# A change to a kernel

A Trainium2 kernel in Tile for eight cores. Each change is traced through the code before it is run; then its result is given, and at the end why.

## The inputs

From the reference program:

~~~python
kernel_name = 'mk_early_fusion_d1_tok_img768_r4_cf69c9'
~~~

The reference program's inputs, by name, type and shape, before any split over the cores:

~~~text
x: bfloat16 [128, 3, 224, 224]
txt: bfloat16 [128, 77, 192]
L0_tok_W: bfloat16 [192, 768]
L0_tok_b: bfloat16 [192]
L0_tok_pos: bfloat16 [1, 196, 192]
L0_attn_theta: bfloat16 [96]
L0_attn_W_combine: bfloat16 [192, 96]
L0_ffn_router_w: bfloat16 [192, 4]
L0_ffn_router_b: bfloat16 [4]
L0_ffn_w1: bfloat16 [4, 192, 192]
L0_ffn_b1: bfloat16 [4, 192]
L0_ffn_w2: bfloat16 [4, 192, 192]
L0_ffn_b2: bfloat16 [4, 192]
~~~

## The kernel

This version passes the check below.

~~~python
import math
import numpy as np
from concourse import bass, mybir
from concourse.libnrt import CoreAddress, get_fabric, logical_to_physical_core_id
BF = mybir.dt.bfloat16
F32 = mybir.dt.float32
I32 = mybir.dt.int32
ALU = mybir.AluOpType
ACTF = mybir.ActivationFunctionType
PE = mybir.EngineType.PE
POOL = mybir.EngineType.Pool
SP = mybir.EngineType.SP
ACT = mybir.EngineType.Activation
NI = 16
GI = 4
NG = NI // GI
NT = 2 * GI + 1
S = 274
SP_ = 278
RO, T0, T1 = 0, 18, 146
TOFF = (T0, T1)
HST = 2 * S
STR = 4 * HST + SP_
BW = STR // 5
RND = 12582912.0
TWO_PI = 6.283185
BIG = 1.0e30
PIECES = [(g_, tuple(range(GI)), 0, NT) for g_ in range(NG - 1)] + [(NG - 1, (0, 1, 2), 0, 6), (NG - 1, (3, 4), 6, NT)]
def input_shard_spec():
    b = ("core_a", "core_b", "hbm")
    return {"x": (b, None, None, None), "txt": (b, None, None)}
def _route(arm):
    tgt = arm.logical - arm.logical % 8
    phys = logical_to_physical_core_id(tgt % 128, arm.node_id_4)
    dst = CoreAddress.from_physical(phys)
    mask = get_fabric().get_dma_mask(arm.pa.rid, int(arm.pa.se_id), dst.rid, int(dst.se_id))
    return dst.pnc, dst.rid, mask
def _arm_of(arm, r):
    base = arm.logical - arm.logical % 8
    return [a for a in (type(arm)(k, n=128) for k in range(128)) if a.logical == base + r][0]
def kernel(tc, ins, outs):
    nc = tc.nc
    out = outs[0]
    x, txt = ins["x"], ins["txt"]
    v, s, g, t = nc.vector, nc.scalar, nc.gpsimd, nc.tensor
    from contextlib import ExitStack
    es = ExitStack()
    with es:
        P = lambda name, bufs, **k: es.enter_context(tc.tile_pool(name=name, bufs=bufs, **k))
        cp = P("const", 1)
        xp = P("xp", 6)
        hp = P("hp", 2)
        vp = P("vp", 2)
        wk = P("wk", 2)
        ep = P("ep", 2)
        fp = P("fp", 1)
        dp = P("dram", 1, space=bass.MemoryType.DRAM)
        pss = P("pss", 2, space=bass.MemoryType.PSUM)
        psm = P("psm", 2, space=bass.MemoryType.PSUM)
        def mtile(shape, dt=F32):
            return psm.tile(shape, dt, name="m", tag="m")
        def stile():
            return pss.tile([128, 3, 512], F32, name="sc", tag="sc")
        rv = [dp.tile([7, len(im), 273, 192], BF, name=f"rv{c}") for c, (gi, im, k0, k1) in enumerate(PIECES)]
        wnat = cp.tile([128, 2, 768], BF, name="wnat")
        W = ins["L0_tok_W"]
        nc.sync.dma_start(out=wnat[:, 0, :], in_=W[0:128, :])
        nc.sync.dma_start(out=wnat[0:64, 1, :], in_=W[128:192, :])
        def inline(name, arr):
            tb = nc.inline_tensor(np.ascontiguousarray(arr.astype(np.float32)))
            tl = cp.tile(list(arr.shape), BF, name=name)
            g.dma_start(out=tl[:], in_=tb[:])
            return tl
        ident = inline("ident", np.eye(128))
        sel = np.zeros((128, GI, 128))
        for b in range(GI):
            for j in range(4):
                for i in range(17):
                    sel[32 * b + i, b, 32 * j + i] = 1
        sel = inline("sel", sel)
        bd = np.zeros((128, 3, 4, 9))
        for j in range(4):
            bd[32 * j:32 * j + 32, :, j, :] = 1
        bd = inline("bd", bd.reshape(128, 108))
        mk = np.zeros((96, 4))
        for p in range(96):
            mk[p, (p // 8) % 4] = 1
        mkr = inline("mkr", np.repeat(mk, 32, axis=1).reshape(96, 4, 32))
        mkt = nc.inline_tensor(np.ascontiguousarray(mk.astype(np.float32)))
        mask4 = cp.tile([96, 4], F32, name="mask4")
        halfpi = cp.tile([128, 1], F32, name="halfpi")
        v.memset(halfpi[:], math.pi / 2)
        xts, hG = {}, {}
        def load_txt(gi):
            hg = hp.tile([128, NT, 192], BF, name="hg", bufs=3)
            g.memset(hg[:, 8, :], 0.0)
            for b in range(GI):
                nc.sync.dma_start(out=hg[32 * b:32 * b + 17, 8, :], in_=txt[gi * GI + b, 60:77, :])
            for b in range(GI):
                nc.sync.dma_start(out=hg[98:128, 2 * b:2 * b + 2, :], in_=txt[gi * GI + b, 0:60, :].rearrange("(p j) d -> p j d", j=2))
            hG[gi] = hg
        def load_img(im):
            xt = xp.tile([96, 3137], BF, name="xt")
            src = x[im].rearrange("c (h p) w -> c p h w", p=16)
            for c in range(3):
                nc.sync.dma_start(out=xt[16 * c:16 * c + 16, 1:3137].rearrange("p (h w) -> p h w", h=14), in_=src[c])
            for c in range(3):
                nc.sync.dma_start(out=xt[48 + 16 * c:64 + 16 * c, 0:3136].rearrange("p (h w) -> p h w", h=14), in_=src[c])
            xts[im] = xt
        warm = cp.tile([128, 512], BF, name="warm")
        v.memset(warm[:], 0.0)
        wps = mtile([128, 512])
        for _ in range(12):
            t.matmul(wps[:], warm[:, 0:128], warm[:], start=True, stop=True)
        load_img(0)
        posb = cp.tile([98, 2, 192], F32, name="posb")
        pos_t = cp.tile([98, 2, 192], BF, name="pos_t")
        nc.sync.dma_start(out=pos_t[:], in_=ins["L0_tok_pos"][0].rearrange("(p j) d -> p j d", j=2))
        b_t = cp.tile([98, 192], BF, name="b_t")
        nc.sync.dma_start(out=b_t[:], in_=ins["L0_tok_b"][None, :].broadcast_to([98, 192]))
        th = cp.tile([128, 96], BF, name="th")
        nc.sync.dma_start(out=th[:], in_=ins["L0_attn_theta"][None, :].broadcast_to([128, 96]))
        load_txt(0)
        nc.sync.dma_start(out=mask4[:], in_=mkt[:])
        for im in range(1, GI):
            load_img(im)
        wcn = cp.tile([128, 2, 96], BF, name="wcn")
        nc.sync.dma_start(out=wcn[:, 0, :], in_=ins["L0_attn_W_combine"][0:128, :])
        nc.sync.dma_start(out=wcn[0:64, 1, :], in_=ins["L0_attn_W_combine"][128:192, :])
        wp = cp.tile([128, 2, 8, 2, 48], BF, name="wp")
        for k, n in ((0, 128), (1, 64)):
            for par in range(2):
                v.tensor_copy(wp[0:n, k, :, par, :], wnat[0:n, k, :].rearrange("h (q m r) -> h r m q", m=8, r=2)[:, par])
        wt = cp.tile([96, 8, 192], BF, name="wt")
        for mh in range(2):
            for k, n, o in ((0, 128, 0), (1, 64, 128)):
                ps = mtile([96, 4, n], BF)
                for m in range(4):
                    t.transpose(ps[:, m, :], wp[0:n, k, 4 * mh + m, :, :].rearrange("h r q -> h (r q)"), ident[0:n, 0:n])
                v.tensor_copy(wt[:, 4 * mh:4 * mh + 4, o:o + n], ps[:])
        v.tensor_tensor(posb[:], pos_t[:], b_t[:, None, :].broadcast_to([98, 2, 192]), op=ALU.add)
        def reduce_turns(u, f, tmp):
            v.tensor_scalar(tmp, u, 0.25, RND, op0=ALU.add, op1=ALU.add)
            v.scalar_tensor_tensor(f, tmp, RND, u, op0=ALU.subtract, op1=ALU.subtract, reverse1=True)
        ct = cp.tile([128, 96], BF, name="ct")
        thu = cp.tile([128, 96], F32, name="thu")
        thw = cp.tile([128, 96], F32, name="thw")
        thf = cp.tile([128, 96], F32, name="thf")
        rwa = cp.tile([128, 4], BF, name="rwa")
        rwb = cp.tile([128, 4], BF, name="rwb")
        rb = cp.tile([128, 4], BF, name="rb")
        w1a = cp.tile([128, 4, 192], BF, name="w1a")
        w1b = cp.tile([128, 4, 192], BF, name="w1b")
        w2c = cp.tile([128, 6, 192], BF, name="w2c")
        b2a = cp.tile([128, 192], BF, name="b2a")
        wcT = cp.tile([96, 192], BF, name="wcT")
        atRs = [cp.tile([128, 96], BF, name=f"atR{i}") for i in range(2)]
        dpads = [cp.tile([128, NT, 128], BF, name=f"dpad{i}") for i in range(2)]
        zps = [cp.tile([128, NT, 256], BF, name=f"zp{i}") for i in range(2)]
        def load_consts():
            w1 = ins["L0_ffn_w1"]
            g.memset(rwb[64:128], 0.0)
            g.memset(w1b[64:128], 0.0)
            g.memset(w1b[64:68], -BIG)
            g.memset(b2a[:], 0.0)
            for i in range(2):
                g.memset(atRs[i][:], 0.0)
                g.memset(dpads[i][:], 0.0)
                g.memset(zps[i][:, :, 192:256], 0.0)
            nc.sync.dma_start(out=rwa[:], in_=ins["L0_ffn_router_w"][0:128, :])
            nc.sync.dma_start(out=rwb[0:64], in_=ins["L0_ffn_router_w"][128:192, :])
            nc.sync.dma_start(out=rb[:], in_=ins["L0_ffn_router_b"][None, :].broadcast_to([128, 4]))
            nc.sync.dma_start(out=w1a[:], in_=w1[:, 0:128, :].rearrange("e k h -> k e h"))
            nc.sync.dma_start(out=w1b[0:64], in_=w1[:, 128:192, :].rearrange("e k h -> k e h"))
            for e in range(4):
                nc.sync.dma_start(out=w1b[64 + e:65 + e, e, :], in_=ins["L0_ffn_b1"][e:e + 1, :])
            nc.sync.dma_start(out=w2c[:], in_=ins["L0_ffn_w2"].rearrange("e h d -> (e h) d").rearrange("(c k) d -> k c d", k=128))
            nc.sync.dma_start(out=b2a[64:68, :], in_=ins["L0_ffn_b2"][:, :])
        def wc_prep():
            ps = mtile([96, 192], BF)
            t.transpose(ps[:, 0:128], wcn[:, 0, :], ident[:])
            t.transpose(ps[:, 128:192], wcn[0:64, 1, :], ident[0:64, 0:64])
            v.tensor_copy(wcT[:], ps[:])
        def bn(st, src, k):
            v.bn_stats(st[:, k, :], src[:, k, :])
        def ln_stats(st, a0, a1):
            n = a1 - a0
            mvt = wk.tile([128, 6, NT], F32, name="mv", tag="mv", bufs=3)
            mean, var, y, a, d, rs = (mvt[:, i, 0:n] for i in range(6))
            st = st[:, a0:a1]
            me, mo = st[:, :, 1], st[:, :, 4]
            v.tensor_tensor(d, me, mo, op=ALU.subtract)
            v.tensor_tensor(var, st[:, :, 2], st[:, :, 5], op=ALU.add)
            v.scalar_tensor_tensor(d, d, 0.25, d, op0=ALU.mult, op1=ALU.mult)
            v.tensor_scalar(var, var, 1.0 / 192, 1e-5, op0=ALU.mult, op1=ALU.add)
            v.tensor_tensor(var, var, d, op=ALU.add)
            v.tensor_tensor(mean, me, mo, op=ALU.add)
            v.tensor_single_scalar(y.bitcast(I32), var.bitcast(I32), 1, op=ALU.logical_shift_right)
            v.tensor_scalar_mul(mean, mean, 0.5)
            v.tensor_scalar(y.bitcast(I32), y.bitcast(I32), -1.0, float(0x5F3759DF), op0=ALU.mult, op1=ALU.add)
            for _ in range(2):
                v.scalar_tensor_tensor(a, y, -0.5, y, op0=ALU.mult, op1=ALU.mult)
                v.tensor_tensor(a, a, var, op=ALU.mult)
                v.scalar_tensor_tensor(y, a, 1.5, y, op0=ALU.add, op1=ALU.mult)
            return mean, y, rs
        VG, ST = {}, {}
        def start_group(gi):
            va = vp.tile([128, NT, 12, 9], BF, name="va")
            g.memset(va[:, :, :, 8:9], 1.0)
            qq = vp.tile([128, NT, 128], BF, name="qq")
            g.memset(qq[:, :, 96:128], 0.0)
            qT = vp.tile([96, GI, SP_], BF, name="qT")
            g.memset(qT[:, :, S:SP_], 0.0)
            qM = vp.tile([96, GI, 4, SP_], BF, name="qM")
            qR = vp.tile([96, GI, 128], BF, name="qR")
            vb = vp.tile([128, GI, 108], BF, name="vb")
            VG[gi] = (va, qq, qT, qM, qR, vb)
            ST[gi] = wk.tile([128, NT, 6], F32, name="sta", tag="sta")
        def embed(im):
            gi, b = im // GI, im % GI
            xt, hg = xts[im], hG[gi]
            ps = mtile([98, 2, 192])
            for j in range(2):
                for m in range(8):
                    c0 = 1 + 2 * m + 16 * j
                    t.matmul(ps[:, j, :], xt[0:96, c0:c0 + 32 * 97 + 1:32], wt[:, m, :], start=(m == 0), stop=(m == 7))
            v.tensor_tensor(hg[0:98, 2 * b:2 * b + 2, :], ps[:], posb[:], op=ALU.add)
            bn(ST[gi], hg, 2 * b)
            bn(ST[gi], hg, 2 * b + 1)
        def ln_cos_a(gi, a0, a1):
            hg = hG[gi]
            mean, y, rs = ln_stats(ST[gi], a0, a1)
            n = a1 - a0
            v.tensor_scalar_mul(rs, y, 1.0 / (2 * math.pi))
            u = wk.tile([128, NT, 96], F32, name="u", bufs=1)
            w = wk.tile([128, NT, 96], F32, name="w", bufs=1)
            for k in range(n):
                v.tensor_scalar(u[:, k, :], hg[:, a0 + k, 0:96], mean[:, k:k + 1], rs[:, k:k + 1], op0=ALU.subtract, op1=ALU.mult)
            f = wk.tile([128, NT, 96], F32, name="f", bufs=1)
            reduce_turns(u[:, 0:n], f[:, 0:n], w[:, 0:n])
            return f
        def ln_cos_b(gi, a0, a1, f):
            n = a1 - a0
            va, qq = VG[gi][:2]
            c = wk.tile([128, NT, 96], BF, name="c", bufs=1)
            s.activation(c[:, 0:n], f[:, 0:n], ACTF.Sin, bias=halfpi[:], scale=TWO_PI)
            v.tensor_tensor(qq[:, a0:a1, 0:96], c[:, 0:n], ct[:, None, :].broadcast_to([128, n, 96]), op=ALU.mult)
            g.tensor_copy(va[:, a0:a1, :, 0:8], qq[:, a0:a1, 0:96].rearrange("p n (h d) -> p n h d", d=8))
        def prep_vb(gi):
            va, vb = VG[gi][0], VG[gi][5]
            ps = mtile([128, GI, 108])
            for b in range(GI):
                t.matmul(ps[:, b, :], sel[:, b, :], va[:, 8, :, :].rearrange("p h d -> p (h d)"), start=True, stop=True, skip_group_check=True)
            v.tensor_tensor(vb[:], ps[:], bd[:, None, :].broadcast_to([128, GI, 108]), op=ALU.mult)
        def prep(gi, b0, n, eng):
            va, qq, qT, qM, qR, vb = VG[gi]
            ps = mtile([128, n, SP_], BF)
            for i in range(n):
                b = b0 + i
                for k, o, w_, idn in ((8, RO, 18, ident[:, 32 * b:32 * b + 18]), (2 * b, T0, 128, ident[:]), (2 * b + 1, T1, 128, ident[:])):
                    t.transpose(ps[:, i, o:o + w_], qq[:, k, :], idn)
            v.tensor_copy(qT[:, b0:b0 + n, 0:S], ps[0:96, :, 0:S])
            eng.tensor_tensor(qR[:, b0:b0 + n].rearrange("p n (j k) -> p n j k", j=4), qT[:, b0:b0 + n, None, 0:32].broadcast_to([96, n, 4, 32]), mkr[:, None].broadcast_to([96, n, 4, 32]), op=ALU.mult)
            for j in range(4):
                eng.tensor_scalar_mul(qM[:, b0:b0 + n, j, :], qT[:, b0:b0 + n], mask4[:, j:j + 1])
        def scores(im, k, E):
            gi, b = im // GI, im % GI
            va, qq, qT, qM, qR, vb = VG[gi]
            sc = stile()
            lo, hi = BW * k, BW * (k + 1)
            segs = []
            for j in range(4):
                for tt in range(2):
                    a0 = HST * j + S * tt
                    segs.append((a0, a0 + S, j, tt))
            segs.append((4 * HST, STR, None, None))
            for a0, a1, j, tt in segs:
                a, e = max(lo, a0), min(hi, a1)
                if a >= e:
                    continue
                for gr in range(3):
                    rows = slice(32 * gr, 32 * gr + 32)
                    if j is None:
                        w_ = qR[rows, b, :]
                    else:
                        w_ = qM[rows, b, j, TOFF[tt]:TOFF[tt] + 128]
                    t.matmul(sc[:, gr, a - lo:e - lo], w_, qT[rows, b, a - a0:e - a0], start=True, stop=True, skip_group_check=True)
            s.activation(E[:, :, lo:hi], sc[:, :, 0:BW], ACTF.Exp, scale=1.0 / math.sqrt(8.0))
        def pv_mm(im, E, pv, si):
            gi, b = im // GI, im % GI
            va, vb = VG[gi][0], VG[gi][5]
            so = (T0, T1, RO)[si]
            for gr in range(3):
                t.matmul(pv[:, si, 36 * gr:36 * gr + 36], E[:, gr, 4 * HST + so:4 * HST + so + 128], vb[:, b, 36 * gr:36 * gr + 36], start=(si == 0 and gr == 0), stop=False, skip_group_check=True)
                for j in range(4):
                    hd = 4 * gr + j
                    for tt in range(2):
                        o = HST * j + S * tt + so
                        t.matmul(pv[:, si, 9 * hd:9 * hd + 9], E[:, gr, o:o + 128], va[:, 2 * b + tt, hd, :], start=False, stop=(si == 2 and gr == 2 and j == 3 and tt == 1), skip_group_check=True)
        def tail_thunks(im, E, h2, atR, st2):
            gi, b = im // GI, im % GI
            box = {}
            def a():
                box["pv"] = mtile([128, 3, 108])
                pv_mm(im, E, box["pv"], 0)
            def a2():
                pv_mm(im, E, box["pv"], 1)
            def a3():
                pv = box["pv"]
                pv_mm(im, E, pv, 2)
                pvh = pv[:].rearrange("p s (h d) -> p s h d", d=9)
                rc = wk.tile([128, 3, 12], F32, name="rc")
                v.reciprocal(rc[:], pvh[:, :, :, 8])
                at = wk.tile([128, 2, 96], BF, name="at")
                v.tensor_tensor(at[:].rearrange("p s (h d) -> p s h d", d=8), pvh[:, 0:2, :, 0:8], rc[:, 0:2, :, None].broadcast_to([128, 2, 12, 8]), op=ALU.mult)
                v.tensor_tensor(atR[32 * b:32 * b + 17].rearrange("p (h d) -> p h d", d=8), pvh[0:17, 2, :, 0:8], rc[0:17, 2, :, None].broadcast_to([17, 12, 8]), op=ALU.mult)
                box["at"] = at
            def c():
                ps = mtile([96, 2, 128], BF)
                for j in range(2):
                    t.transpose(ps[:, j, :], box["at"][:, j, :], ident[:])
                aT = wk.tile([96, 2, 128], BF, name="aT")
                v.tensor_copy(aT[:], ps[:])
                box["aT"] = aT
            def d():
                ps = mtile([128, 2, 192])
                for j in range(2):
                    t.matmul(ps[:, j, :], box["aT"][:, j, :], wcT[:], start=True, stop=True, skip_group_check=True)
                v.tensor_tensor(h2[:, 2 * b:2 * b + 2, :], ps[:], hG[gi][:, 2 * b:2 * b + 2, :], op=ALU.add)
                bn(st2, h2, 2 * b)
                bn(st2, h2, 2 * b + 1)
            return [a, a2, a3, c, d]
        def attn_rem(gi, h2, atR, st2):
            ps = mtile([96, 128], BF)
            t.transpose(ps[:], atR[:], ident[:])
            aT = wk.tile([96, 128], BF, name="aTr")
            v.tensor_copy(aT[:], ps[:])
            ps = mtile([128, 192])
            t.matmul(ps[:], aT[:], wcT[:], start=True, stop=True)
            v.tensor_tensor(h2[:, 8, :], ps[:], hG[gi][:, 8, :], op=ALU.add)
            bn(st2, h2, 8)
        def ffn_thunks(pi, h2, st2):
            gi, ims, a0, a1 = PIECES[pi]
            n = a1 - a0
            z = zps[pi % 2]
            dpad = dpads[pi % 2]
            box = {}
            pre, mid, post = [], [], []
            def p0():
                mean, y, rs = ln_stats(st2, a0, a1)
                for k in range(n):
                    v.tensor_scalar(z[:, k, 0:192], h2[:, a0 + k, :], mean[:, k:k + 1], y[:, k:k + 1], op0=ALU.subtract, op1=ALU.mult)
                hz = fp.tile([128, NT, 192], BF, name="hz", bufs=2)
                g.tensor_tensor(hz[:, 0:n], h2[:, a0:a1], z[:, 0:n, 0:192], op=ALU.add)
                box["hz"] = hz
                box["za"] = fp.tile([128, NT, 128], BF, name="za", bufs=2)
                box["zb"] = fp.tile([128, NT, 128], BF, name="zb", bufs=2)
            pre.append(p0)
            def ptr(k0, m, which):
                def f():
                    ps = mtile([128, 8, 128], BF)
                    for k in range(m):
                        t.transpose(ps[:, k, :], z[:, k0 + k, 128 * which:128 * which + 128], ident[:])
                    dst = box["zb"] if which else box["za"]
                    v.tensor_copy(dst[:, k0:k0 + m, :], ps[:, 0:m, :])
                return f
            for which in range(2):
                for k0 in range(0, n, 5):
                    pre.append(ptr(k0, min(5, n - k0), which))
            def router():
                za, zb = box["za"], box["zb"]
                lp = mtile([128, NT, 4])
                for k in range(n):
                    t.matmul(lp[:, k, :], za[:, k, :], rwa[:], start=True, stop=False, skip_group_check=True)
                    t.matmul(lp[:, k, :], zb[:, k, :], rwb[:], start=False, stop=True, skip_group_check=True)
                lgt = fp.tile([128, NT, 4], F32, name="lg")
                lg = lgt[:, 0:n]
                v.tensor_tensor(lg, lp[:, 0:n], rb[:, None, :].broadcast_to([128, n, 4]), op=ALU.add)
                mx = fp.tile([128, NT], F32, name="mx")
                v.tensor_reduce(mx[:, 0:n], lg, axis=mybir.AxisListType.X, op=ALU.max)
                get = fp.tile([128, NT, 4], F32, name="ge")
                ge = get[:, 0:n]
                v.tensor_tensor(ge, lg, mx[:, 0:n, None].broadcast_to([128, n, 4]), op=ALU.is_ge)
                v.tensor_copy(dpad[:, 0:n, 64:65], ge[:, :, 0:1])
                for e in range(1, 4):
                    v.tensor_tensor(dpad[:, 0:n, 64 + e:65 + e], ge[:, :, e - 1:e], ge[:, :, e:e + 1], op=ALU.is_lt)
                    if e < 3:
                        v.tensor_tensor(ge[:, :, e:e + 1], ge[:, :, e - 1:e], ge[:, :, e:e + 1], op=ALU.max)
            pre.append(router)
            def onehot(k0, m):
                def f():
                    ps = mtile([128, 8, 128], BF)
                    for k in range(m):
                        t.transpose(ps[:, k, :], dpad[:, k0 + k, :], ident[:])
                    v.tensor_copy(box["zb"][64:68, k0:k0 + m, :], ps[64:68, 0:m, :])
                return f
            for k0 in range(0, n, 5):
                pre.append(onehot(k0, min(5, n - k0)))
            w1af = w1a[:].rearrange("p e h -> p (e h)")
            w1bf = w1b[:].rearrange("p e h -> p (e h)")
            def f1(c):
                def f():
                    if c == 0:
                        box["gT"] = fp.tile([128, 6, NT * 128], BF, name="gT")
                    zaf = box["za"][:].rearrange("p n k -> p (n k)")
                    zbf = box["zb"][:].rearrange("p n k -> p (n k)")
                    sc = stile()
                    scf = sc[:].rearrange("p a b -> p (a b)")
                    N = 128 * n
                    for zf, wf, st_ in ((zaf, w1af, True), (zbf, w1bf, False)):
                        for o in range(0, N, 512):
                            e = min(o + 512, N)
                            t.matmul(scf[:, o:e], wf[:, 128 * c:128 * c + 128], zf[:, o:e], start=st_, stop=not st_, skip_group_check=True)
                    s.activation(box["gT"][:, c, 0:N], scf[:, 0:N], ACTF.Gelu)
                return f
            for c in range(6):
                mid.append(f1(c))
            def f2(k0, m):
                def f():
                    if k0 == 0:
                        box["og"] = fp.tile([128, NT, 192], BF, name="og", bufs=2)
                    gT, og = box["gT"], box["og"]
                    ps = mtile([128, 2, 192])
                    for k in range(m):
                        for c in range(6):
                            t.matmul(ps[:, k, :], gT[:, c, 128 * (k0 + k):128 * (k0 + k) + 128], w2c[:, c, :], start=(c == 0), stop=False, skip_group_check=True)
                        t.matmul(ps[:, k, :], box["zb"][:, k0 + k, :], b2a[:], start=False, stop=True, skip_group_check=True)
                    v.tensor_tensor(og[:, k0:k0 + m, :], ps[:, 0:m, :], box["hz"][:, k0:k0 + m, :], op=ALU.add)
                return f
            for k0 in range(0, n, 2):
                post.append(f2(k0, min(2, n - k0)))
            post.append(lambda: send(pi, box["og"]))
            return pre, mid, post
        es.enter_context(tc.manual_schedule(engines={mybir.EngineType.Activation, PE}))
        cc = es.enter_context(tc.collective(replica_groups=[list(range(8))], shared_outs=[r[:] for r in rv], sems=len(PIECES)))
        state = {"entry": True}
        def send(pi, og):
            gi, ims, a0, a1 = PIECES[pi]
            ni = len(ims)
            nmain = a1 - a0 - (1 if a1 == NT else 0)
            rem = a1 == NT
            for arm in tc.SwitchCoreId([POOL, SP], n=128):
                r = arm.logical % 8
                if r == 0:
                    if pi == 0:
                        cc.wait_entry_barrier(synchronizes=[rv[0][:]])
                    parts = [(out, GI * gi)]
                    kw = None
                    put = lambda d, s_: nc.sync.dma_start(out=d, in_=s_)
                    base = lambda b: out[GI * gi + b]
                else:
                    pid, rid, mask = _route(arm)
                    kw = dict(remote_sem=cc.sems[pi], pid=pid, routing_id=rid, dma_engine_mask=mask)
                    put = lambda d, s_: cc.remote_dma(d, s_, **kw)
                b0 = a0 // 2
                nb = nmain // 2
                if r == 0:
                    dm = out[GI * gi + b0:GI * gi + b0 + nb, 0:256, :]
                else:
                    dm = rv[pi][r - 1][0:nb, 0:256, :]
                put(dm.rearrange("b (p j) d -> p b j d", j=2), og[:, 0:nmain, :].rearrange("p (b j) d -> p b j d", j=2))
                if rem:
                    for b in range(GI):
                        if r == 0:
                            dr = out[GI * gi + b, 256:273, :]
                        elif nb == GI:
                            dr = rv[pi][r - 1][b, 256:273, :]
                        else:
                            dr = rv[pi][r - 1][nb, 17 * b:17 * b + 17, :]
                        put(dr, og[32 * b:32 * b + 17, nmain, :])
        def recv(pi):
            gi, ims, a0, a1 = PIECES[pi]
            rem = a1 == NT
            nb = (a1 - a0) // 2
            for arm in tc.SwitchCoreId([POOL, SP], n=128):
                if arm.logical % 8 != 0:
                    continue
                tot = 0
                for q in range(1, 8):
                    tot += bin(_route(_arm_of(arm, q))[2]).count("1")
                cc.wait_inc(cc.sems[pi], tot * (1 + (GI if rem else 0)), acquire=[rv[pi][:]])
                for q in range(7):
                    i0 = (q + 1) * NI + GI * gi
                    if nb == GI:
                        nc.sync.dma_start(out=out[i0:i0 + GI].rearrange("b (p j) d -> (b p) (j d)", p=91), in_=rv[pi][q].rearrange("b (p j) d -> (b p) (j d)", p=91))
                        continue
                    nc.sync.dma_start(out=out[i0 + a0 // 2:i0 + a0 // 2 + nb, 0:256, :], in_=rv[pi][q][0:nb, 0:256, :])
                    if rem:
                        nc.sync.dma_start(out=out[i0:i0 + GI, 256:273, :], in_=rv[pi][q][nb, 0:17 * GI, :].rearrange("(b r) d -> b r d", b=GI))
        start_group(0)
        bn(ST[0], hG[0], 8)
        v.tensor_scalar_mul(thu[:], th[:], 1.0 / (2 * math.pi))
        reduce_turns(thu[:], thf[:], thw[:])
        s.activation(ct[:], thf[:], ACTF.Sin, bias=halfpi[:], scale=TWO_PI)
        f = ln_cos_a(0, 8, 9)
        ln_cos_b(0, 8, 9, f)
        embed(0)
        f = ln_cos_a(0, 0, 2)
        ln_cos_b(0, 0, 2, f)
        embed(1)
        prep_vb(0)
        prep(0, 0, 1, v)
        load_consts()
        wc_prep()
        fbox = {}
        def ahead(gi):
            def st():
                start_group(gi)
                bn(ST[gi], hG[gi], 8)
                embed(gi * GI)
            emb = [st] + [lambda b=b: embed(gi * GI + b) for b in range(1, GI)]
            lna = lambda: fbox.__setitem__(gi, ln_cos_a(gi, 0, NT))
            mid = [lambda: ln_cos_b(gi, 0, NT, fbox[gi])]
            post = [lambda: prep_vb(gi), lambda: prep(gi, 0, 2, g), lambda: prep(gi, 2, 2, g)]
            return emb, lna, mid, post
        def weave(a, b):
            r, n, m = [], len(a), len(b)
            ia = ib = 0
            while ia < n or ib < m:
                if ib >= m or (ia < n and ia * m <= ib * n):
                    r.append(a[ia])
                    ia += 1
                else:
                    r.append(b[ib])
                    ib += 1
            return r
        def spread(units, bg, lead=1):
            n = len(units)
            for u in units[:lead]:
                u()
            rest = units[lead:]
            m = len(rest) + 1
            for i in range(m):
                for th_ in bg[len(bg) * i // m:len(bg) * (i + 1) // m]:
                    th_()
                if i < len(rest):
                    rest[i]()
        prev_tail = []
        pend_ffn = None
        for gi in range(NG):
            h2 = hp.tile([128, NT, 192], BF, name="h2")
            st2 = wk.tile([128, NT, 6], F32, name="stb", tag="stb")
            atR = atRs[gi % 2]
            last = gi == NG - 1
            if not last:
                load_txt(gi + 1)
                for im in range(GI * (gi + 1), GI * (gi + 2)):
                    load_img(im)
            fpre = fmid = fpost = []
            if pend_ffn is not None:
                fpre, fmid, fpost = pend_ffn
            emb, lna, amid, apost = [], None, [], []
            if not last:
                emb, lna, amid, apost = ahead(gi + 1)
            if last:
                preA, midA, postA = ffn_thunks(NG - 1, h2, st2)
                preB, midB, postB = ffn_thunks(NG, h2, st2)
            for b in range(GI):
                im = gi * GI + b
                E = ep.tile([128, 3, STR], BF, name="E")
                units = [lambda k=k, E=E, im=im: scores(im, k, E) for k in range(5)]
                bg, late = [], []
                if b == 0:
                    if gi == 0:
                        bg = [lambda: fbox.__setitem__("b", ln_cos_a(0, 2, 4)), lambda: embed(2), lambda: embed(3)]
                    else:
                        bg, late = emb[:2], fpre[:1]
                if b == 1:
                    if gi == 0:
                        bg = [lambda: fbox.__setitem__("c", ln_cos_a(0, 4, 8))] + emb[:2]
                    else:
                        bg = weave(fpre[1:], emb[2:])
                if b == 2:
                    if gi == 0:
                        bg = emb[2:] + [lna]
                    else:
                        bg = fpre[len(fpre):]
                        if lna:
                            bg = [lna]
                if b == 3:
                    bg = weave(fpost, apost)
                    if last:
                        bg, late = fpost, preA
                spread(units, weave(prev_tail, bg) + late)
                prev_tail = tail_thunks(im, E, h2, atR, st2)
                if b == 3:
                    prev_tail.append(lambda gi=gi, h2=h2, atR=atR, st2=st2: attn_rem(gi, h2, atR, st2))
                if gi == 0 and b == 0:
                    ln_cos_b(0, 2, 4, fbox["b"])
                    prep(0, 1, 1, v)
                if gi == 0 and b == 1:
                    ln_cos_b(0, 4, 8, fbox["c"])
                    prep(0, 2, 2, v)
                if b == 2:
                    for u in weave(fmid, prev_tail) if fmid else []:
                        u()
                    if fmid:
                        prev_tail = []
                    for u in amid:
                        u()
            if not last:
                pend_ffn = ffn_thunks(gi, h2, st2)
            else:
                for th_ in weave(prev_tail, midA) + weave(preB, postA) + midB + postB:
                    th_()
        for pi in range(len(PIECES)):
            recv(pi)
~~~

## The check

Each version is built for the chip and then run in the instruction-level simulator with its race detector on. The run must end, and the outputs must be finite and agree with the reference within bounds. A version can fail by a data race, a semaphore race, a deadlock, NaN or inf, wrong values, a read of memory that it has not written, or a refusal by the build. The simulator fills memory that was never written with NaN and refuses most reads of bytes that still belong to an earlier tile. Tile gives a tile its slot at its first write; tiles of one tag take their slots in the order in which the code first writes them, while other ready work may be reordered; a deadlock over slots is found when the kernel is built.

## Change 1, to the kernel above

~~~diff
--- before.py
+++ after.py
@@ -215,21 +215,35 @@
             qR = vp.tile([96, GI, 128], BF, name="qR")
             vb = vp.tile([128, GI, 108], BF, name="vb")
             VG[gi] = (va, qq, qT, qM, qR, vb)
-            ST[gi] = wk.tile([128, NT, 6], F32, name="sta", tag="sta")
+        def st_of(gi):
+            if gi not in ST:
+                ST[gi] = wk.tile([128, NT, 6], F32, name="sta", tag="sta", bufs=3)
+                bn(ST[gi], hG[gi], 8)
+            return ST[gi]
+        def embed_halves(im):
+            gi, b = im // GI, im % GI
+            box = {}
+            def half(j):
+                def f():
+                    if j == 0:
+                        box["ps"] = mtile([98, 2, 192])
+                    ps, xt = box["ps"], xts[im]
+                    for m in range(8):
+                        c0 = 1 + 2 * m + 16 * j
+                        t.matmul(ps[:, j, :], xt[0:96, c0:c0 + 32 * 97 + 1:32], wt[:, m, :], start=(m == 0), stop=(m == 7))
+                    if j == 1:
+                        hg = hG[gi]
+                        v.tensor_tensor(hg[0:98, 2 * b:2 * b + 2, :], ps[:], posb[:], op=ALU.add)
+                        bn(st_of(gi), hg, 2 * b)
+                        bn(st_of(gi), hg, 2 * b + 1)
+                return f
+            return [half(0), half(1)]
         def embed(im):
-            gi, b = im // GI, im % GI
-            xt, hg = xts[im], hG[gi]
-            ps = mtile([98, 2, 192])
-            for j in range(2):
-                for m in range(8):
-                    c0 = 1 + 2 * m + 16 * j
-                    t.matmul(ps[:, j, :], xt[0:96, c0:c0 + 32 * 97 + 1:32], wt[:, m, :], start=(m == 0), stop=(m == 7))
-            v.tensor_tensor(hg[0:98, 2 * b:2 * b + 2, :], ps[:], posb[:], op=ALU.add)
-            bn(ST[gi], hg, 2 * b)
-            bn(ST[gi], hg, 2 * b + 1)
+            for h in embed_halves(im):
+                h()
         def ln_cos_a(gi, a0, a1):
             hg = hG[gi]
-            mean, y, rs = ln_stats(ST[gi], a0, a1)
+            mean, y, rs = ln_stats(st_of(gi), a0, a1)
             n = a1 - a0
             v.tensor_scalar_mul(rs, y, 1.0 / (2 * math.pi))
             u = wk.tile([128, NT, 96], F32, name="u", bufs=1)
@@ -262,7 +276,7 @@
             v.tensor_copy(qT[:, b0:b0 + n, 0:S], ps[0:96, :, 0:S])
             eng.tensor_tensor(qR[:, b0:b0 + n].rearrange("p n (j k) -> p n j k", j=4), qT[:, b0:b0 + n, None, 0:32].broadcast_to([96, n, 4, 32]), mkr[:, None].broadcast_to([96, n, 4, 32]), op=ALU.mult)
             for j in range(4):
-                eng.tensor_scalar_mul(qM[:, b0:b0 + n, j, :], qT[:, b0:b0 + n], mask4[:, j:j + 1])
+                v.tensor_scalar_mul(qM[:, b0:b0 + n, j, :], qT[:, b0:b0 + n], mask4[:, j:j + 1])
         def scores(im, k, E):
             gi, b = im // GI, im % GI
             va, qq, qT, qM, qR, vb = VG[gi]
@@ -488,7 +502,6 @@
                     if rem:
                         nc.sync.dma_start(out=out[i0:i0 + GI, 256:273, :], in_=rv[pi][q][nb, 0:17 * GI, :].rearrange("(b r) d -> b r d", b=GI))
         start_group(0)
-        bn(ST[0], hG[0], 8)
         v.tensor_scalar_mul(thu[:], th[:], 1.0 / (2 * math.pi))
         reduce_turns(thu[:], thf[:], thw[:])
         s.activation(ct[:], thf[:], ACTF.Sin, bias=halfpi[:], scale=TWO_PI)
@@ -503,16 +516,6 @@
         load_consts()
         wc_prep()
         fbox = {}
-        def ahead(gi):
-            def st():
-                start_group(gi)
-                bn(ST[gi], hG[gi], 8)
-                embed(gi * GI)
-            emb = [st] + [lambda b=b: embed(gi * GI + b) for b in range(1, GI)]
-            lna = lambda: fbox.__setitem__(gi, ln_cos_a(gi, 0, NT))
-            mid = [lambda: ln_cos_b(gi, 0, NT, fbox[gi])]
-            post = [lambda: prep_vb(gi), lambda: prep(gi, 0, 2, g), lambda: prep(gi, 2, 2, g)]
-            return emb, lna, mid, post
         def weave(a, b):
             r, n, m = [], len(a), len(b)
             ia = ib = 0
@@ -535,23 +538,34 @@
                     th_()
                 if i < len(rest):
                     rest[i]()
+        def lna(gi):
+            def f():
+                start_group(gi)
+                fbox[gi] = ln_cos_a(gi, 0, NT)
+            return f
+        loads = {0: (range(4, 9), (1, 2)), 1: (range(9, 13), (3,)), 2: (range(13, 16), ()), 3: ((), ())}
+        behind = {(0, 0): (2, 3), (0, 1): (4, 5), (0, 2): (6, 7), (0, 3): (8,)}
+        for q in range(1, 3):
+            behind.update({(q, 0): (4 * q + 5,), (q, 1): (4 * q + 6, 4 * q + 7), (q, 2): (4 * q + 8,) if q == 1 else (), (q, 3): ()})
         prev_tail = []
         pend_ffn = None
+        post_late = []
+        recv_at = None
         for gi in range(NG):
             h2 = hp.tile([128, NT, 192], BF, name="h2")
             st2 = wk.tile([128, NT, 6], F32, name="stb", tag="stb")
             atR = atRs[gi % 2]
             last = gi == NG - 1
-            if not last:
-                load_txt(gi + 1)
-                for im in range(GI * (gi + 1), GI * (gi + 2)):
-                    load_img(im)
+            ims, txs = loads[gi]
+            for q in txs[:1] if gi == 0 else ():
+                load_txt(q)
+            for im in ims:
+                load_img(im)
+            for q in txs[1:] if gi == 0 else txs:
+                load_txt(q)
             fpre = fmid = fpost = []
             if pend_ffn is not None:
                 fpre, fmid, fpost = pend_ffn
-            emb, lna, amid, apost = [], None, [], []
-            if not last:
-                emb, lna, amid, apost = ahead(gi + 1)
             if last:
                 preA, midA, postA = ffn_thunks(NG - 1, h2, st2)
                 preB, midB, postB = ffn_thunks(NG, h2, st2)
@@ -559,29 +573,38 @@
                 im = gi * GI + b
                 E = ep.tile([128, 3, STR], BF, name="E")
                 units = [lambda k=k, E=E, im=im: scores(im, k, E) for k in range(5)]
-                bg, late = [], []
+                emb = []
+                for q in behind.get((gi, b), ()):
+                    emb += embed_halves(q)
+                bg, late = emb, []
                 if b == 0:
                     if gi == 0:
-                        bg = [lambda: fbox.__setitem__("b", ln_cos_a(0, 2, 4)), lambda: embed(2), lambda: embed(3)]
+                        bg = [lambda: fbox.__setitem__("b", ln_cos_a(0, 2, 4))] + emb
                     else:
-                        bg, late = emb[:2], fpre[:1]
+                        bg = weave(emb, post_late)
+                        late = fpre[:1]
                 if b == 1:
                     if gi == 0:
-                        bg = [lambda: fbox.__setitem__("c", ln_cos_a(0, 4, 8))] + emb[:2]
+                        bg = [lambda: fbox.__setitem__("c", ln_cos_a(0, 4, 8))] + emb
                     else:
-                        bg = weave(fpre[1:], emb[2:])
+                        bg = weave(fpre[1:5], emb)
                 if b == 2:
+                    bg = weave(fpre[5:], emb)
                     if gi == 0:
-                        bg = emb[2:] + [lna]
+                        late = [lna(gi + 1)]
+                    elif not last:
+                        bg = [lna(gi + 1)] + bg
+                if b == 3:
+                    if not last:
+                        bg = weave(fpost[:3] + emb, [lambda gi=gi: prep_vb(gi + 1), lambda gi=gi: prep(gi + 1, 0, 2, g), lambda gi=gi: prep(gi + 1, 2, 2, g)])
+                        post_late = fpost[3:]
                     else:
-                        bg = fpre[len(fpre):]
-                        if lna:
-                            bg = [lna]
-                if b == 3:
-                    bg = weave(fpost, apost)
-                    if last:
                         bg, late = fpost, preA
                 spread(units, weave(prev_tail, bg) + late)
+                if gi > 1 and b == 1:
+                    recv(gi - 2)
+                if last and b == 3:
+                    recv(gi - 1)
                 prev_tail = tail_thunks(im, E, h2, atR, st2)
                 if b == 3:
                     prev_tail.append(lambda gi=gi, h2=h2, atR=atR, st2=st2: attn_rem(gi, h2, atR, st2))
@@ -592,16 +615,16 @@
                     ln_cos_b(0, 4, 8, fbox["c"])
                     prep(0, 2, 2, v)
                 if b == 2:
-                    for u in weave(fmid, prev_tail) if fmid else []:
-                        u()
                     if fmid:
+                        for u in weave(fmid, prev_tail):
+                            u()
                         prev_tail = []
-                    for u in amid:
-                        u()
+                    if not last:
+                        ln_cos_b(gi + 1, 0, NT, fbox[gi + 1])
             if not last:
                 pend_ffn = ffn_thunks(gi, h2, st2)
             else:
                 for th_ in weave(prev_tail, midA) + weave(preB, postA) + midB + postB:
                     th_()
-        for pi in range(len(PIECES)):
+        for pi in range(NG - 1, len(PIECES)):
             recv(pi)
~~~

### Trace

1. The diff, hunk by hunk.
 - `start_group` no longer allocates `ST[gi]`. `st_of` creates it on demand (tag `sta`, bufs 3) and does `bn(..., 8)`.
 - `embed` becomes two thunks, `half(0)` and `half(1)`, sharing one `mtile` (tag `m`, pool `psm`).
 - `ln_cos_a` reads `st_of(gi)`.
 - In `prep` the `qM` multiplies move from `eng` to `v`.
 - The explicit `bn(ST[0], hG[0], 8)` and `ahead` are removed. `lna(gi)`, `loads` and `behind` are added.
 - Image and text loads are redistributed (`xt`, 6 buffers; `hg`, 3 buffers).
 - The background lists for b = 0..3 are rebuilt, with `post_late`.
 - `recv` calls move into the groups; the final loop starts at `NG - 1`.
 - After b == 2, `ln_cos_b(gi + 1, ...)` runs directly.

2. `sta`: who writes it before `ln_stats`? `ln_cos_a(0, 8, 9)` calls `st_of(0)`, which writes row 8 from `hG[0]`, filled by `load_txt(0)`. `embed(0)` then writes rows 0 and 1 before `ln_cos_a(0, 0, 2)`. ST[3] is made at embed 12 in (1,2) and takes the slot of ST[0], last read in (0,1). This closes.

3. `qM` on the Vector engine: input `qT` is bf16 in SBUF, the scalar `mask4` is [96,1] F32, the output is in SBUF. Every operand starts at partition 0, so no quadrants differ. It is legal.

4. Are all sixteen images loaded before they are embedded, and do the slots come free? Loads: 0..3 early, 4..8 in group 0, 9..12 in group 1, 13..15 in group 2. Embeds: 0 and 1 early, then 2,3 / 4,5 / 6,7 / 8 in group 0, 9 / 10,11 / 12 in group 1, 13 / 14,15 in group 2. Image 8 takes the slot of image 2, embedded in (0,0). Image 12 takes that of 6, embedded in (0,2). None needs a later embed that depends on itself.

5. `hg`: `load_txt(3)` stands at the start of group 1 and needs the slot of `hG[0]`, still read by thunk `d` of image 3 and by `attn_rem(0)` in (1,0). Does that cycle? The first writers of hg3 are GpSimd and DMA, which are not in `manual_schedule(engines={Activation, PE})`. The readers of hg0 depend on nothing in hg3, and embed 12 comes in (1,2). Other ready work can go ahead, so no cycle appears.

6. The `m` tag. `psm` has 2 buffers. `pss` holds 2 tiles of 3 banks (6 banks), so `psm` has exactly the remaining 2 banks. Two kinds of `m` tile now stay open across thunks. One is `box["pv"]`, first written in `a` and last written and read in `a3`. The other is the embed `ps`, first written in `half(0)` and last written in `half(1)`. Previously `embed` was one thunk, so only `pv` spanned thunks. Question: does any weave place a third `m` allocation while both are open?

7. (0,1): `prev_tail` is a, a2, a3, c, d; bg is lnc, 4_0, 4_1, 5_0, 5_1. With n = m = 5 the weave alternates: a, lnc, a2, 4_0, a3, 4_1, c, 5_0, d, 5_1. At 4_0 both slots are held; a3 and 4_1 add no tile. `c` then takes the slot `pv` left. This one closes.

8. (0,2): bg is 6_0, 6_1, 7_0, 7_1. The weave with 5 and 4 gives a, 6_0, a2, 6_1, a3, 7_0, c, 7_1, d. At most two are open. This one also closes.

9. (0,3): `behind[(0,3)]` is (8,), so emb = [8_0, 8_1]. At gi = 0 `fpost` is empty. Inner weave of [8_0, 8_1] with [prep_vb, prep, prep], n = 2, m = 3: 0 <= 0 takes 8_0; 3 <= 0 fails, prep_vb; 3 <= 2 fails, prep; 3 <= 4 takes 8_1; then prep. So bg = 8_0, prep_vb, prep, 8_1, prep.
 `prev_tail` is the five thunks of image 2, because at (0,2) `fmid` is empty and the list is not cleared. Outer weave, n = m = 5: a, 8_0, a2, prep_vb, a3, prep, c, 8_1, d, prep. `spread` only inserts `scores`, which use `pss`.

10. Slots along that order: `a` opens `pv` (slot A). 8_0 opens the embed `ps` (slot B). a2 writes A again. `prep_vb` calls `mtile([128, GI, 108])`, and its first matmul needs a slot. A is released only after `a3`, which has the si = 2 matmuls and the `v.reciprocal` and `tensor_tensor` reads. B is released only after 8_1's matmuls and the `tensor_tensor` into `hg`. Both sets of matmuls come later on PE.

11. Could PE run `a3` ahead of `prep_vb`? `manual_schedule(engines={mybir.EngineType.Activation, PE})` names PE, so its order is the code's order. The Trainium skill's TensorE page says that MATMULs stay in program order and only weight loads are pulled ahead, so the hardware gives no way out. The matmul of `prep_vb` therefore waits for a slot whose release depends on PE instructions behind it. That is a cycle over slots, on every schedule that keeps the PE order.

12. Another place, (1,1): `fpre[1:5]` is four `ptr` thunks and emb is 10_0, 10_1, 11_0, 11_1. The outer weave starts a, ptr, 10_0, a2, ptr. The second `ptr` again wants a third `m` tile while `pv` and 10_0 are open, so the pattern recurs.

13. Remaining places. `start_group(2)` in (1,2) reuses the va set of group 0, last read in (1,0). `post_late` holds f2 thunks and `send`, run at the next group's b = 0 before `gT` is rewritten in `fmid`. `recv` covers 0 at gi = 2, 1 and 2 at gi = 3, then 3 and 4: each piece once, after its own `send` in code order. No separate fault shows there.

14. Weighing: data and values look intact everywhere traced. The one fault is the third `m` tile at (0,3), repeated at (1,1), with two slots and a fixed PE order. It does not depend on timing and is met while slots are being assigned, before any run. The forecast is a deadlock over PSUM slots. The remaining doubt is whether the manual schedule lets PE move `a3` forward.

Verdict before the run: it deadlocks (chance of passing: 6 in 100).

### Result

The version deadlocked.

~~~text
concourse.bass_interp.DeadlockException: Deadlock detected!
Tile hg_1298 (needed by I-1299, InstMemset from kernel.py::96) is waiting for a slot of tag 'hg' (without tag= or offset=, a tile's tag is its name) of pool 'hp' (bufs=3); all of that tag's slots are held by hg_176, hg_418, hg_463.
Tile va_1764 (needed by I-1765, InstMemset from kernel.py::209) is waiting for a slot of tag 'va' (without tag= or offset=, a tile's tag is its name) of pool 'vp' (bufs=2); all of that tag's slots are held by va_1022, va_265.
Tile qT_1768 (needed by I-1769, InstMemset from kernel.py::213) is waiting for a slot of tag 'qT' (without tag= or offset=, a tile's tag is its name) of pool 'vp' (bufs=2); all of that tag's slots are held by qT_1026, qT_269.
Tile qq_3566 (needed by I-3567, InstMemset from kernel.py::211) is waiting for a slot of tag 'qq' (without tag= or offset=, a tile's tag is its name) of pool 'vp' (bufs=2); all of that tag's slots are held by qq_1024, qq_1766.
Tile m_1150 (needed by I-1151, InstMatmult from kernel.py::267) is waiting for a slot of tag 'm' (without tag= or offset=, a tile's tag is its name) of pool 'psm' (bufs=2); all of that tag's slots are held by m_1075, m_1103.
Tile xt_2272 (needed by I-2273, InstDMACopy from kernel.py::106) is waiting for a slot of tag 'xt' (without tag= or offset=, a tile's tag is its name) of pool 'xp' (bufs=6); all of that tag's slots are held by xt_1270, xt_1277, xt_1284, xt_1291, xt_2265, xt_456.
If the tiles on a line above must be live at the same time, raise bufs= for their tag or give some of them another tag.
Core 0, ins I-1152, InstMatmult from kernel.py::267 deadlocked waiting for instruction I-1151, InstMatmult from kernel.py::267 to start in instruction I-1152
Core 0, ins I-1153, InstMatmult from kernel.py::267 deadlocked waiting for instruction I-1152, InstMatmult from kernel.py::267 to start in instruction I-1153
[cut]
~~~

## Trying a fix

Steps 9 to 11 found it: m_1150, wanted by I-1151 at line 267, `prep_vb`, finds m_1075 (`pv`) and m_1103 (image 8's embed tile) open. Step 12 names the same slip at (1,1). Each half must release its own tile, which cures every weave.

~~~diff
--- before.py
+++ after.py
@@ -223,18 +223,13 @@
         def embed_halves(im):
             gi, b = im // GI, im % GI
-            box = {}
             def half(j):
                 def f():
-                    if j == 0:
-                        box["ps"] = mtile([98, 2, 192])
-                    ps, xt = box["ps"], xts[im]
+                    ps, xt = mtile([98, 192]), xts[im]
                     for m in range(8):
                         c0 = 1 + 2 * m + 16 * j
-                        t.matmul(ps[:, j, :], xt[0:96, c0:c0 + 32 * 97 + 1:32], wt[:, m, :], start=(m == 0), stop=(m == 7))
-                    if j == 1:
-                        hg = hG[gi]
-                        v.tensor_tensor(hg[0:98, 2 * b:2 * b + 2, :], ps[:], posb[:], op=ALU.add)
-                        bn(st_of(gi), hg, 2 * b)
-                        bn(st_of(gi), hg, 2 * b + 1)
+                        t.matmul(ps[:], xt[0:96, c0:c0 + 32 * 97 + 1:32], wt[:, m, :], start=(m == 0), stop=(m == 7))
+                    hg = hG[gi]
+                    v.tensor_tensor(hg[0:98, 2 * b + j, :], ps[:], posb[:, j, :], op=ALU.add)
+                    bn(st_of(gi), hg, 2 * b + j)
                 return f
             return [half(0), half(1)]
~~~

Only `pv` now stays open across thunks, so every other `m` tile can use the second slot and release it within its thunk. The sums, the `hg` rows and the statistics keep their values. The `hg`, `va`, `qT` and `xt` waits should clear, since their old tiles are last used earlier in the code. The remaining risk is a fault hidden behind the deadlock, chiefly in the `recv` calls moved into the groups. Chance of passing: 87 in 100.

The patched version passed the check.

The pass confirms that the deadlock is gone and that no second fault shows in the check, the moved `recv` calls included; the patched version was not run on a chip. The patch cures the fault and keeps the halves spread, giving up only the joint add over both. "Each half must release its own tile" is too strong: giving each `si` of `pv` a tile of its own, evacuated within its thunk, would also leave only one tile open across thunks.

The reason given for the waits holds for `va`, `qT` and `xt`, and not for `hg`: `load_txt(3)` stands at the start of group 1, and `hG[0]` is last read after it, by thunk `d` of image 3 and by `attn_rem(0)` in (1,0). That wait clears because these readers need nothing from the new tile, and its first writers, the `g.memset` and the DMAs, can wait while PE and the other ready work go on.

## Why change 1 failed

The rule comes from the message and the code: the first write of a tile waits for a free slot of its tag, and `manual_schedule` keeps PE in code order, so when that first write is itself a PE instruction, a release that depends on later PE work never comes. In the first kernel `pv` also spanned thunks, but `embed` was whole, so at most two `m` tiles were open.

On a chip. The build stops while the instructions are being ordered, so no program exists and nothing reaches a chip.

The trace in hindsight. Steps 9 to 11 decided it: the weave order of (0,3), the two open `m` tiles and PE's fixed order. Steps 13 and 14 fall short. Step 13 clears `post_late`, yet at (2,0) the weave starts a, 13_0, a2, f2, and that `f2` asks for a third `m` tile. At (2,1) the order of (1,1) comes again. So step 14's list of places, (0,3) and (1,1), is incomplete.

The doubt left in step 14, whether PE could move `a3` forward, is settled: it did not. The recurrence at (1,1) in step 12 was not shown by the failing run, since (0,3) stops first. The patched version has it at none of these places: no embed tile outlives its thunk, and `pv` alone still spans three, which leaves one slot for every other `m` tile.

To carry over. When a thunk is split so that a tile stays open across the pieces, write out the woven order and count open tiles of that tag against `bufs` at every point where another is first written, given an engine kept in code order.
